# A change to a kernel

A Trainium2 kernel in Tile for eight cores. Each change is traced through the code before it is run; then its result is given, and at the end why.

## The inputs

From the reference program:

~~~python
kernel_name = 'mk_prb_d1_jaxref_r4_78d7f6'
_drawn_inputs = setup_float32
def setup_float32(seed: int=0):
    np.random.seed(seed)
    _w = jnp.asarray
    def _L0_attn_setup():
        import jax, jax.numpy as jnp
        import numpy as np
        D_MODEL = 256
        D_STATE = 16
        D_CONV = 4
        EXPAND = 2
        D_INNER = D_MODEL * EXPAND
        B_SZ = 2
        SEQ = 1024
        key = jax.random.key(0)
        ks = jax.random.split(key, 11)
        rn = lambda i, shape, scale=1.0: jax.random.normal(ks[i], shape, jnp.float32) * scale
        return {'x': rn(0, (B_SZ, SEQ, D_MODEL)), 'W_in': rn(1, (D_MODEL, D_INNER), D_MODEL ** (-0.5)), 'b_in': rn(2, (D_INNER,), 0.01), 'conv_w': rn(3, (D_INNER, 1, D_CONV), 0.1), 'conv_b': rn(4, (D_INNER,), 0.01), 'A': rn(5, (D_STATE, D_STATE), 0.1), 'Bp': rn(6, (D_STATE,)), 'Cp': rn(7, (D_STATE,)), 'Dp': rn(8, (1,)), 'W_out': rn(9, (D_INNER, D_MODEL), D_INNER ** (-0.5)), 'b_out': rn(10, (D_MODEL,), 0.01)}
    _L0_attn_in = _L0_attn_setup()
    def _L0_ffn_setup():
        import jax, jax.numpy as jnp
        import numpy as np
        NUM_HEADS = 16
        TOP_K = 2
        key = jax.random.key(0)
        ks = jax.random.split(key, 5)
        B, S, D, E = (4, 512, 256, 8)
        scale = 0.02
        return {'x': jax.random.normal(ks[0], (B, S, D), dtype=jnp.float32), 'W_qkv': jax.random.normal(ks[1], (D, 3 * D), dtype=jnp.float32) * scale, 'b_qkv': jnp.zeros((3 * D,), dtype=jnp.float32), 'W_gate': jax.random.normal(ks[2], (D, E), dtype=jnp.float32) * scale, 'b_gate': jnp.zeros((E,), dtype=jnp.float32), 'W_experts': jax.random.normal(ks[3], (E, D, D), dtype=jnp.float32) * scale, 'b_experts': jnp.zeros((E, D), dtype=jnp.float32)}
    _L0_ffn_in = _L0_ffn_setup()
    _d = {'L0_attn_x': _L0_attn_in['x'], 'L0_attn_W_in': _L0_attn_in['W_in'], 'L0_attn_b_in': _L0_attn_in['b_in'], 'L0_attn_conv_w': _L0_attn_in['conv_w'], 'L0_attn_conv_b': _L0_attn_in['conv_b'], 'L0_attn_A': _L0_attn_in['A'], 'L0_attn_Bp': _L0_attn_in['Bp'], 'L0_attn_Cp': _L0_attn_in['Cp'], 'L0_attn_Dp': _L0_attn_in['Dp'], 'L0_attn_W_out': _L0_attn_in['W_out'], 'L0_attn_b_out': _L0_attn_in['b_out'], 'L0_ffn_W_qkv': _L0_ffn_in['W_qkv'], 'L0_ffn_b_qkv': _L0_ffn_in['b_qkv'], 'L0_ffn_W_gate': _L0_ffn_in['W_gate'], 'L0_ffn_b_gate': _L0_ffn_in['b_gate'], 'L0_ffn_W_experts': _L0_ffn_in['W_experts'], 'L0_ffn_b_experts': _L0_ffn_in['b_experts']}
    _x0 = _d['L0_attn_x']
    _d['L0_attn_x'] = jax.random.normal(jax.random.fold_in(jax.random.key(0), 1), (8, 512, 256), dtype=_x0.dtype)
    del _x0
    return _d
def setup_float32(seed=0):
    import zlib
    import numpy as np
    out = dict(_drawn_inputs(seed))
    spreads = {'L0_ffn_b_qkv': (0.0, 0.1),
     'L0_ffn_b_gate': (0.0, 0.273),
     'L0_ffn_b_experts': (0.0, 0.361)}
    factors = {'L0_attn_b_in': 8.0, 'L0_attn_b_out': 6.082, 'L0_ffn_W_qkv': 4.433}
    for name, (base, spread) in spreads.items():
        noise = np.random.default_rng([zlib.crc32(name.encode()), seed]).standard_normal(out[name].shape)
        drawn = base * np.exp(spread * noise) if base else spread * noise
        out[name] = jnp.asarray(drawn.astype(out[name].dtype))
    for name, factor in factors.items():
        out[name] = (out[name] * factor).astype(out[name].dtype)
    return out
def setup_inputs():
    return {k: jnp.asarray(v).astype(jnp.bfloat16) for k, v in setup_float32(0).items()}
~~~

## The kernel

This version passes the check below.

~~~python
import concourse.bass as bass
import concourse.tile as tile
from concourse import mybir
from concourse.libnrt import PhysicalAddress, get_dma_mask_from_physical, logical_to_physical_core_id
BF = mybir.dt.bfloat16
F32 = mybir.dt.float32
ALU = mybir.AluOpType
AF = mybir.ActivationFunctionType
AX = mybir.AxisListType
ENG = mybir.EngineType
ALL = ("core_a", "core_b", "hbm")
def input_shard_spec():
    return {"L0_attn_x": (ALL, None, None)}
def kernel(tc: tile.TileContext, ins: dict, outs: list) -> None:
    nc = tc.nc
    with (
        tc.sbuf_pool(name="const", bufs=1) as cp,
        tc.sbuf_pool(name="work", bufs=2) as wp,
        tc.sbuf_pool(name="pt", bufs=14) as ptp,
        tc.psum_pool(name="sc", bufs=5) as scp,
        tc.psum_pool(name="mm", bufs=1) as mmp,
    ):
        with tc.manual_schedule(engines={ENG.PE, ENG.Activation, ENG.DVE, ENG.Pool, ENG.SP}):
            o_sb, every = _body(tc, nc, ins, cp, wp, ptp, scp, mmp)
            _gather(tc, nc, outs[0], o_sb, every)
def _gather(tc, nc, out, o_sb, every):
    ts = bass.ts
    with tc.collective(replica_groups=[list(range(8))], shared_outs=[e[:] for e in every], sems=4) as cc:
        for arm in tc.SwitchCoreId([ENG.Pool, ENG.SP], n=128):
            rank = arm.logical % 8
            base = arm.logical - rank
            dst = PhysicalAddress.from_phys(logical_to_physical_core_id(base))
            if rank == 0:
                cc.wait_entry_barrier(synchronizes=[e[:] for e in every])
                total = 0
                for r in range(1, 8):
                    m = get_dma_mask_from_physical(logical_to_physical_core_id(base + r), dst.phys)
                    total += bin(m).count("1")
                for s in range(4):
                    nc.sync.dma_start(out=out[0, ts(s, 128), :], in_=o_sb[s][:])
                    cc.wait_inc(cc.sems[s], total, acquire=[every[s][:]])
                    nc.sync.dma_start(out=out[1:8, ts(s, 128), :].rearrange("r p d -> p r d"), in_=every[s][:])
            else:
                mask = get_dma_mask_from_physical(int(arm) % 128, dst.phys)
                for s in range(4):
                    cc.remote_dma(every[s][:, rank - 1, :], o_sb[s][:], remote_sem=cc.sems[s],
                                  pid=dst.pnc, routing_id=dst.rid, dma_engine_mask=mask)
def _body(tc, nc, ins, cp, wp, ptp, scp, mmp):
    ts = bass.ts
    V, P, S, T = nc.vector, nc.gpsimd, nc.scalar, nc.tensor
    kp = nc.dram_tensor("kp_scratch", [1, 640], BF)
    cd = nc.dram_tensor("c_scratch", [32, 128], BF)
    x = ins["L0_attn_x"]
    x_sb = cp.tile([128, 4, 256], BF, name="x_sb")
    xv = x[0, :, :].rearrange("(s p) d -> p s d", p=128)
    nc.sync.dma_start(out=x_sb[:, 0:2, :], in_=xv[:, 0:2, :])
    nc.scalar.dma_start(out=x_sb[:, 2:4, :], in_=xv[:, 2:4, :])
    a_bf = cp.tile([16, 32], BF, name="a_bf")
    A = ins["L0_attn_A"]
    nc.scalar.dma_start(out=a_bf[:, 0:16], in_=A[:, :])
    nc.scalar.dma_start(out=a_bf[:, 16:32], in_=A[:, :].rearrange("i j -> j i"))
    wqkv = cp.tile([128, 2, 768], BF, name="wqkv")
    wv = ins["L0_ffn_W_qkv"][:, :].rearrange("(c p) n -> p c n", p=128)
    nc.sync.dma_start(out=wqkv[:, :, 0:512], in_=wv[:, :, 0:512])
    bq_bf = cp.tile([128, 6], BF, name="bq_bf")
    nc.sync.dma_start(out=bq_bf[:], in_=ins["L0_ffn_b_qkv"][:].rearrange("(c p) -> p c", p=128))
    bc_bf = cp.tile([16, 2], BF, name="bc_bf")
    nc.sync.dma_start(out=bc_bf[:, 0:1], in_=ins["L0_attn_Bp"][:].unsqueeze(1))
    nc.sync.dma_start(out=bc_bf[:, 1:2], in_=ins["L0_attn_Cp"][:].unsqueeze(1))
    nc.sync.dma_start(out=wqkv[:, :, 512:768], in_=wv[:, :, 512:768])
    wones = cp.tile([128, 512], BF, name="wones")
    V.memset(wones[:], 1.0)
    ones = wones[:, 0:128]
    dum = cp.tile([128, 1], F32, name="dum")
    V.memset(dum[:], 0.0)
    zk = cp.tile([1, 128], BF, name="zk")
    V.memset(zk[:], 0.0)
    eps = cp.tile([128, 1], F32, name="eps")
    V.memset(eps[:], 1e-5)
    S.activation(out=dum[:], in_=dum[:], func=AF.Sqrt)
    ident = cp.tile([128, 128], BF, name="ident")
    P.affine_select(out=ident[:], in_=ones, pattern=[[-1, 128]], base=0, channel_multiplier=1,
                    compare_op=ALU.is_equal, fill=0.0)
    wg = cp.tile([128, 2, 8], BF, name="wg")
    P.dma_start(out=wg[:], in_=ins["L0_ffn_W_gate"][:, :].rearrange("(c p) n -> p c n", p=128))
    bg = cp.tile([128, 8], BF, name="bg")
    P.dma_start(out=bg[:], in_=ins["L0_ffn_b_gate"][:].unsqueeze(0).broadcast_to([128, 8]))
    ones_f = cp.tile([128, 4, 2], F32, name="ones_f")
    P.memset(ones_f[:], 1.0)
    blk = cp.tile([128, 4, 2], F32, name="blk")
    P.affine_select(out=blk[:], in_=ones_f[:], pattern=[[-32, 4], [-16, 2]], base=0, channel_multiplier=1,
                    compare_op=ALU.is_ge, fill=0.0)
    P.affine_select(out=blk[:], in_=blk[:], pattern=[[32, 4], [16, 2]], base=15, channel_multiplier=-1,
                    compare_op=ALU.is_ge, fill=0.0)
    vext = cp.tile([128, 4, 16, 17], BF, name="vext")
    P.memset(vext[:, :, :, 16:17], 1.0)
    S0 = cp.tile([16, 32], F32, name="S0")
    X = cp.tile([16, 16], F32, name="Xall")
    Y = cp.tile([16, 32], F32, name="Yall")
    P.tensor_copy(out=X[:, 0:1], in_=bc_bf[:, 0:1])
    P.tensor_copy(out=Y[:, 0:1], in_=bc_bf[:, 1:2])
    nc.sync.dma_start(out=kp[0:1, 0:128], in_=zk[:])
    d_bf = cp.tile([1, 1], BF, name="d_bf")
    nc.sync.dma_start(out=d_bf[:], in_=ins["L0_attn_Dp"][:].unsqueeze(1))
    cw_bf = cp.tile([128, 4, 4], BF, name="cw_bf")
    nc.sync.dma_start(out=cw_bf[:], in_=ins["L0_attn_conv_w"][:, 0, :].rearrange("(c p) j -> p c j", p=128))
    cb_bf = cp.tile([128, 4, 2], BF, name="cb_bf")
    nc.sync.dma_start(out=cb_bf[:, :, 0], in_=ins["L0_attn_conv_b"][:].rearrange("(c p) -> p c", p=128))
    nc.sync.dma_start(out=cb_bf[:, :, 1], in_=ins["L0_attn_b_in"][:].rearrange("(c p) -> p c", p=128))
    win = cp.tile([128, 2, 512], BF, name="win")
    nc.sync.dma_start(out=win[:], in_=ins["L0_attn_W_in"][:, :].rearrange("(c p) n -> p c n", p=128))
    wex = cp.tile([128, 8, 2, 256], BF, name="wex")
    for e2 in range(2):
        nc.sync.dma_start(out=wex[:, ts(e2, 4), :, :],
                          in_=ins["L0_ffn_W_experts"][ts(e2, 4), :, :].rearrange("e (c p) n -> p e c n", p=128))
    wout = cp.tile([128, 4, 256], BF, name="wout")
    def general(shape, dt=F32, tag="gen"):
        return mmp.tile(shape, dt, name=tag, tag=tag)
    warm = general([128, 512], tag="acc")
    def dummy(n):
        for _ in range(n):
            T.matmul(warm[:, 0:256], lhsT=ones, rhs=wones[:, 0:256], start=True, stop=True)
    st = {"S": S0}
    def chain(step, copy=None):
        copy = copy or V.tensor_copy
        small = general([16, 64])
        sc_ = st["S"]
        PW, PT = sc_[:, 0:16], sc_[:, 16:32]
        if step < 8:
            T.matmul(small[:, 0:16], lhsT=PT, rhs=PW, start=True, stop=True)
            T.matmul(small[:, 16:32], lhsT=PW, rhs=PT, start=True, stop=True)
        n = 2 ** step if step < 4 else 2 ** (step - 4)
        if step < 4:
            T.matmul(small[:, 32:32 + n], lhsT=PT, rhs=X[:, 0:n], start=True, stop=True)
        else:
            T.matmul(small[:, 32:32 + n], lhsT=PW, rhs=Y[:, 0:n], start=True, stop=True)
        if step < 8:
            s2 = cp.tile([16, 32], F32, name=f"S{step + 1}")
            copy(out=s2[:], in_=small[:, 0:32])
            st["S"] = s2
        dst = X if step < 4 else Y
        copy(out=dst[:, n:2 * n], in_=small[:, 32:32 + n])
    dummy(18)
    st6 = cp.tile([128, 4, 6], F32, name="st6")
    mv = cp.tile([128, 4, 2], F32, name="mv")
    rstd = cp.tile([128, 4], F32, name="rstd")
    xn = cp.tile([128, 4, 256], BF, name="xn")
    xnT = cp.tile([128, 2, 512], BF, name="xnT")
    for h in range(2):
        for s in (2 * h, 2 * h + 1):
            V.bn_stats(out=st6[:, s, :], in_=x_sb[:, s, :])
        for s in (2 * h, 2 * h + 1):
            V.bn_aggr(out=mv[:, s, :], in_=st6[:, s, :])
        S.activation(out=rstd[:, ts(h, 2)], in_=mv[:, ts(h, 2), 1], func=AF.Sqrt, bias=eps[:])
    S.activation(out=dum[:], in_=dum[:], func=AF.Exp)
    S.activation(out=S0[:], in_=a_bf[:], func=AF.Tanh)
    for h in range(2):
        V.reciprocal(out=rstd[:, ts(h, 2)], in_=rstd[:, ts(h, 2)])
        for s in (2 * h, 2 * h + 1):
            V.tensor_scalar(out=xn[:, s, :], in0=x_sb[:, s, :], scalar1=mv[:, s, 0:1], scalar2=rstd[:, s:s + 1],
                            op0=ALU.subtract, op1=ALU.mult)
    for h in range(2):
        tp = scp.tile([128, 2, 2, 128], BF, name="tp", tag="sc")
        for si in range(2):
            for c in range(2):
                T.transpose(out=tp[:, c, si, :], in_=xn[:, h * 2 + si, ts(c, 128)], identity=ident[:])
        dummy(2 - h)
        V.tensor_copy(out=xnT[:, :, ts(h, 256)], in_=tp[:].rearrange("p c s t -> p c (s t)"))
    mk = cp.tile([128, 2], F32, name="mk")
    bq = cp.tile([128, 6], F32, name="bq")
    V.tensor_reduce(out=mk[:], in_=blk[:].rearrange("p g e -> p e g"), axis=AX.X, op=ALU.add)
    V.tensor_copy(out=bq[:], in_=bq_bf[:])
    qT = [cp.tile([128, 512], BF, name=f"qT{m}") for m in range(2)]
    kT = [[cp.tile([128, 512], BF, name=f"kT{m}{e}") for e in range(2)] for m in range(2)]
    qk_ps = {}
    def qk_mm(m):
        ps = qk_ps[m] = (general([128, 512], tag=("gen", "acc")[m]), general([128, 512], tag=("moe", "gen")[m]))
        for h in range(2):
            for w in (1, 0):
                for c in range(2):
                    T.matmul(ps[w][:, ts(h, 256)], lhsT=wqkv[:, c, w * 256 + m * 128:w * 256 + (m + 1) * 128],
                             rhs=xnT[:, c, ts(h, 256)], start=(c == 0), stop=(c == 1))
    def k_evac(m, e):
        V.tensor_scalar(out=kT[m][e][:], in0=qk_ps[m][1][:], scalar1=bq[:, 2 + m:3 + m],
                        scalar2=mk[:, e:e + 1], op0=ALU.add, op1=ALU.mult)
    t_att = cp.tile([128, 4, 256], F32, name="t_att")
    pts = {}
    def batch(k):
        s, m, e = k // 4, (k // 2) % 2, k % 2
        units = [scp.tile([128, 4, 128], F32, name="s_ps", tag="sc") for _ in range(4)]
        for kt in range(4):
            for r in range(4):
                T.matmul(units[r][:, kt, :], lhsT=kT[m][e][32 * r:32 * r + 32, ts(kt, 128)],
                         rhs=qT[m][32 * r:32 * r + 32, ts(s, 128)], start=True, stop=True)
        for r in range(4):
            pt = ptp.tile([128, 4, 128], BF, name="pt")
            S.activation(out=pt[:], in_=units[r][:], func=AF.Exp, scale=0.25)
            pts[4 * k + r] = pt
    def pv(i):
        s, m = i // 2, i % 2
        acc = general([128, 8, 17], tag="acc")
        for e in range(2):
            for r in range(4):
                pt = pts.pop(8 * i + 4 * e + r)
                hl = 2 * r + e
                for kt in range(4):
                    T.matmul(acc[:, hl, :], lhsT=pt[:, kt, :], rhs=vext[:, kt, m * 8 + hl, :],
                             start=(kt == 0), stop=(kt == 3))
        rc = wp.tile([128, 8], F32, name="rc")
        V.reciprocal(out=rc[:], in_=acc[:, :, 16])
        V.tensor_tensor(out=t_att[:, s, ts(m, 128)].rearrange("p (h d) -> p h d", d=16),
                        in0=acc[:, :, 0:16], in1=rc[:].unsqueeze(2).to_broadcast([128, 8, 16]), op=ALU.mult)
    tasks = []
    def task(cost, slot=0):
        def deco(f):
            tasks.append((cost, slot, f))
            return f
        return deco
    qk_mm(0)
    S.activation(out=qT[0][:], in_=qk_ps[0][0][:], func=AF.Identity, bias=bq[:, 0:1])
    k_evac(0, 0)
    k_evac(0, 1)
    chain(0)
    batch(0)
    cbc = cp.tile([128, 8, 512], BF, name="cbc")
    xc = [[cp.tile([128, 2, 256], BF, name=f"xc{h}{e}") for e in range(8)] for h in range(2)]
    g = cp.tile([128, 4, 8], F32, name="g")
    gm = cp.tile([128, 4, 8], F32, name="gm")
    gi = cp.tile([128, 4, 8], mybir.dt.uint32, name="gi")
    gf = cp.tile([128, 4, 2], F32, name="gf")
    ge = cp.tile([128, 4, 8], F32, name="ge")
    sel = cp.tile([128, 4, 2, 8], F32, name="sel")
    gs = cp.tile([128, 4], F32, name="gs")
    cmb = cp.tile([128, 8, 4], BF, name="cmb")
    io_i = cp.tile([128, 8], mybir.dt.int32, name="io_i")
    io_f = cp.tile([128, 8], F32, name="io_f")
    P.iota(io_i[:], pattern=[[1, 8]], base=0, channel_multiplier=0)
    P.tensor_copy(out=io_f[:], in_=io_i[:])
    lg_ps = general([128, 4, 8], tag="moe")
    lg = lg_ps[:]
    for s in range(4):
        for c in range(2):
            T.matmul(lg[:, s, :], lhsT=xnT[:, c, ts(s, 128)], rhs=wg[:, c, :], start=(c == 0), stop=(c == 1))
    V.tensor_tensor(out=g[:], in0=lg, in1=bg[:].unsqueeze(1).to_broadcast([128, 4, 8]), op=ALU.add)
    for s in range(4):
        V.max(out=gm[:, s, :], in_=g[:, s, :])
    V.tensor_tensor(out=ge[:], in0=g[:], in1=gm[:, :, 0:1].to_broadcast([128, 4, 8]), op=ALU.subtract)
    S.activation(out=ge[:], in_=ge[:], func=AF.Exp)
    for s in range(4):
        V.max_index(out=gi[:, s, :], in_max=gm[:, s, :], in_values=g[:, s, :])
    qk_mm(1)
    V.tensor_scalar(out=qT[1][:], in0=qk_ps[1][0][:], scalar1=bq[:, 1:2], scalar2=None, op0=ALU.add)
    k_evac(1, 0)
    V.tensor_copy(out=gf[:], in_=gi[:, :, 0:2])
    V.tensor_tensor(out=sel[:], in0=gf[:].unsqueeze(3).to_broadcast([128, 4, 2, 8]),
                    in1=io_f[:].unsqueeze(1).unsqueeze(1).to_broadcast([128, 4, 2, 8]), op=ALU.is_equal)
    V.tensor_reduce(out=gs[:], in_=ge[:], axis=AX.X, op=ALU.add)
    V.reciprocal(out=gs[:], in_=gs[:])
    V.tensor_tensor(out=ge[:], in0=ge[:], in1=gs[:].unsqueeze(2).to_broadcast([128, 4, 8]), op=ALU.mult)
    V.tensor_tensor(out=sel[:, :, 0, :], in0=sel[:, :, 0, :], in1=sel[:, :, 1, :], op=ALU.add)
    V.tensor_tensor(out=cmb[:].rearrange("p e s -> p s e"), in0=ge[:], in1=sel[:, :, 0, :], op=ALU.mult)
    k_evac(1, 1)
    brow = cp.tile([128, 256], BF, name="brow")
    cT = cp.tile([128, 512], BF, name="cT")
    upad = cp.tile([128, 4, 520], BF, name="upad")
    P.memset(upad[:, :, 0:8], 0.0)
    P.memset(brow[:], 0.0)
    P.memset(cT[:], 0.0)
    P.memset(cT[0:32, :], 1.0)
    jrev = cp.tile([128, 128], BF, name="jrev")
    P.affine_select(out=jrev[:], in_=ones, pattern=[[1, 128]], base=-127, channel_multiplier=1,
                    compare_op=ALU.is_equal, fill=0.0)
    nc.sync.dma_start(out=brow[0:8, :], in_=ins["L0_ffn_b_experts"][:, :])
    nc.sync.dma_start(out=brow[8:9, :], in_=ins["L0_attn_b_out"][:].unsqueeze(0))
    nc.sync.dma_start(out=brow[9:10, :], in_=ins["L0_ffn_b_qkv"][512:768].unsqueeze(0))
    cw = cp.tile([128, 4, 4], F32, name="cw")
    cb = cp.tile([128, 4, 2], F32, name="cb")
    @task(0.15, 1)
    def _():
        cps = general([32, 128], BF, tag="moe")
        T.transpose(out=cps[:], in_=cmb[:].rearrange("p e s -> p (e s)"), identity=ident[:])
        csb = cp.tile([32, 128], BF, name="csb")
        V.tensor_copy(out=csb[:], in_=cps[:])
        nc.sync.dma_start(out=cd[:, :], in_=csb[:])
        nc.sync.dma_start(out=cbc[:].rearrange("p e t -> p (e t)"),
                          in_=cd[:, :].rearrange("r t -> (r t)").unsqueeze(0).broadcast_to([128, 4096]))
        nc.sync.dma_start(out=cT[0:8, :], in_=cd[:, :].rearrange("(e s) t -> e (s t)", e=8))
        nc.sync.dma_start(out=wout[:], in_=ins["L0_attn_W_out"][:, :].rearrange("(c p) n -> p c n", p=128))
        V.tensor_copy(out=cw[:], in_=cw_bf[:])
        V.tensor_copy(out=cb[:], in_=cb_bf[:])
    def v_task(s2):
        ps = general([128, 2, 256])
        for si in range(2):
            for c in range(2):
                T.matmul(ps[:, si, :], lhsT=xnT[:, c, ts(s2 * 2 + si, 128)], rhs=wqkv[:, c, 512:768],
                         start=(c == 0), stop=(c == 1))
        V.tensor_copy(out=vext[:, 2 * s2:2 * s2 + 2, :, 0:16], in_=ps[:].rearrange("p s (h d) -> p s h d", d=16))
    yc = {}
    vc = [cp.tile([128, 512], BF, name=f"vc{c}") for c in range(4)]
    vn = cp.tile([128, 4, 512], BF, name="vn")
    def u_task(c):
        ps = general([128, 512])
        for k in range(2):
            T.matmul(ps[:], lhsT=win[:, k, ts(c, 128)], rhs=xnT[:, k, :], start=(k == 0), stop=(k == 1))
        V.tensor_scalar(out=upad[:, c, 8:520], in0=ps[:], scalar1=cb[:, c, 1:2], scalar2=None, op0=ALU.add)
    def conv(c, eng, steps):
        if 0 in steps:
            yc[c] = wp.tile([128, 512], F32, name="yconv" if eng is V else "yconvp")
        y = yc[c]
        if 0 in steps:
            eng.tensor_scalar(out=y[:], in0=upad[:, c, 5:517], scalar1=cw[:, c, 0:1], scalar2=cb[:, c, 0:1],
                              op0=ALU.mult, op1=ALU.add)
        for j in range(1, 4):
            if j not in steps:
                continue
            if eng is P:
                t = wp.tile([128, 512], F32, name="tconv")
                P.tensor_scalar(out=t[:], in0=upad[:, c, 5 + j:517 + j], scalar1=cw[:, c, j:j + 1], scalar2=1.0,
                                op0=ALU.mult, op1=ALU.mult)
                P.tensor_tensor(out=y[:] if j < 3 else vc[c][:], in0=t[:], in1=y[:], op=ALU.add)
                continue
            eng.scalar_tensor_tensor(out=y[:] if j < 3 else vc[c][:], in0=upad[:, c, 5 + j:517 + j],
                                   scalar=cw[:, c, j:j + 1], in1=y[:], op0=ALU.mult, op1=ALU.add)
    def tr_task(c):
        ps = general([128, 4, 128], BF)
        for a in range(4):
            T.transpose(out=ps[:, a, :], in_=vc[c][:, ts(a, 128)], identity=ident[:])
        V.tensor_copy(out=vn[:, :, ts(c, 128)], in_=ps[:])
    G = cp.tile([128, 512], BF, name="G")
    def kfin():
        small = general([32, 16])
        T.matmul(small[:], lhsT=Y[:], rhs=X[:], start=True, stop=True)
        kf = cp.tile([32, 16], F32, name="kf")
        V.tensor_copy(out=kf[:], in_=small[:])
        P.tensor_tensor(out=kf[0:1, 0:1], in0=kf[0:1, 0:1], in1=d_bf[:], op=ALU.add)
        kb = cp.tile([32, 16], BF, name="kb")
        P.tensor_scalar(out=kb[:], in0=kf[:], scalar1=0.5, scalar2=1.0, op0=ALU.mult, op1=ALU.mult)
        nc.sync.dma_start(out=kp[0:1, 128:640].rearrange("a (j i) -> (a j) i", i=16), in_=kb[:])
        hk = cp.tile([128, 512], BF, name="hk")
        src = kp[0:1, 0:512]
        nc.sync.dma_start(out=hk[:], in_=bass.AP(tensor=src.tensor, offset=1, ap=[[1, 128], [1, 512]]))
        st["hk"] = hk
    def g_task():
        gps = general([128, 512])
        T.matmul(gps[:], lhsT=jrev[:], rhs=st["hk"][:], start=True, stop=True)
        V.tensor_copy(out=G[:], in_=gps[:])
    yT = [cp.tile([128, 512], BF, name=f"yT{c}") for c in range(4)]
    def z_task(c):
        ps = general([128, 512])
        for a in range(4):
            T.matmul(ps[:, 128 * a:512], lhsT=vn[:, a, ts(c, 128)], rhs=G[:, 0:512 - 128 * a],
                     start=(a == 0), stop=(a == 3), skip_group_check=True)
        th = wp.tile([128, 512], F32, name="th")
        S.activation(out=th[:], in_=ps[:], func=AF.Tanh)
        V.scalar_tensor_tensor(out=yT[c][:], in0=th[:], scalar=1.0, in1=ps[:], op0=ALU.add, op1=ALU.mult)
    base = [cp.tile([128, 256], F32, name=f"base{s}") for s in range(4)]
    def moe_mul(h, e, eng):
        eng.tensor_tensor(out=xc[h][e][:], in0=xnT[:, :, ts(h, 256)],
                          in1=cbc[:, e, ts(h, 256)].unsqueeze(1).to_broadcast([128, 2, 256]), op=ALU.mult)
    mo = {}
    def moe_mm(s, part, last):
        if part == 0:
            mo[s] = general([128, 256], tag="moe")
        half = mo[s][:]
        h, si = s // 2, s % 2
        if part == 0:
            T.matmul(half, lhsT=cT[:, ts(s, 128)], rhs=brow[:], start=True, stop=False, skip_group_check=True)
        for e in range(4 * part, 4 * part + 4):
            for c in range(2):
                T.matmul(half, lhsT=xc[h][e][:, c, ts(si, 128)], rhs=wex[:, e, c, :], start=False,
                         stop=(last and e == 7 and c == 1), skip_group_check=True)
        if last and part == 1:
            V.tensor_tensor(out=base[s][:], in0=half, in1=x_sb[:, s, :], op=ALU.add)
    def wout_mm(s, accumulate):
        half = (mo[s] if accumulate else general([128, 256], tag="moe"))[:]
        for c in range(4):
            T.matmul(half, lhsT=yT[c][:, ts(s, 128)], rhs=wout[:, c, :], start=(c == 0 and not accumulate),
                     stop=(c == 3), skip_group_check=True)
        V.tensor_tensor(out=base[s][:], in0=half, in1=x_sb[:, s, :] if accumulate else base[s][:], op=ALU.add)
    o_sb = [cp.tile([128, 256], BF, name=f"o_sb{s}") for s in range(4)]
    every = [cp.tile([128, 7, 256], BF, name=f"every{s}") for s in range(4)]
    def final(s):
        V.tensor_tensor(out=o_sb[s][:], in0=t_att[:, s, :], in1=base[s][:], op=ALU.add)
    task(0.2, 1)(lambda: chain(1))
    task(0.55, 1)(lambda: v_task(0))
    task(0.2, 1)(lambda: chain(2))
    task(0.55, 1)(lambda: u_task(0))
    task(0.2, 1)(lambda: conv(0, V, (0, 1, 2)))
    task(0.2, 2)(lambda: chain(3))
    task(0.55, 2)(lambda: v_task(1))
    task(0.2, 2)(lambda: chain(4))
    task(0.55, 2)(lambda: u_task(1))
    task(0.2, 2)(lambda: conv(1, P, (0, 1, 2, 3)))
    task(0.2, 2)(lambda: chain(5))
    task(0.2, 2)(lambda: conv(0, V, (3,)))
    task(0.55, 3)(lambda: u_task(2))
    task(0.2, 3)(lambda: chain(6))
    task(0.2, 3)(lambda: conv(2, V, (0, 1)))
    task(0.2, 3)(lambda: chain(7))
    task(0.2, 3)(lambda: conv(2, V, (2, 3)))
    task(0.2, 4)(lambda: chain(8))
    task(0.55, 4)(lambda: u_task(3))
    task(0.2, 4)(lambda: conv(3, V, (0,)))
    task(0.2, 4)(lambda: kfin())
    task(0.2, 4)(lambda: conv(3, V, (1, 2, 3)))
    task(0.3, 5)(lambda: tr_task(2))
    def muls(h, es, eng):
        for e in es:
            moe_mul(h, e, eng)
    task(0.0, 5)(lambda: muls(0, range(0, 4), V))
    task(0.0, 6)(lambda: (muls(0, range(4, 6), P), muls(0, range(6, 8), V)))
    task(0.3, 6)(lambda: tr_task(3))
    task(0.3, 6)(lambda: tr_task(0))
    task(1.2, 6)(lambda: moe_mm(0, 0, True))
    task(0.3, 7)(lambda: tr_task(1))
    task(0.3, 7)(lambda: g_task())
    task(1.1, 7)(lambda: moe_mm(0, 1, True))
    task(0.0, 8)(lambda: muls(1, range(0, 8), P))
    task(0.7, 8)(lambda: z_task(2))
    task(1.2, 8)(lambda: moe_mm(1, 0, True))
    task(0.7, 9)(lambda: z_task(3))
    task(1.1, 9)(lambda: moe_mm(1, 1, True))
    task(0.7, 10)(lambda: z_task(0))
    task(1.2, 10)(lambda: moe_mm(2, 0, False))
    task(0.7, 11)(lambda: z_task(1))
    task(1.1, 11)(lambda: moe_mm(2, 1, False))
    task(0.5, 12)(lambda: wout_mm(2, True))
    task(0.5, 12)(lambda: wout_mm(0, False))
    task(0.5, 13)(lambda: wout_mm(1, False))
    task(0.0, 13)(lambda: (final(0), final(1)))
    task(1.2, 13)(lambda: moe_mm(3, 0, False))
    task(1.1, 14)(lambda: moe_mm(3, 1, False))
    task(0.5, 15)(lambda: wout_mm(3, True))
    run = 0
    done_pv = 0
    tasks.sort(key=lambda t: t[1])
    for k in range(1, 16):
        batch(k)
        if k >= 3 and k % 2 == 1:
            pv(done_pv)
            done_pv += 1
        while run < len(tasks) and tasks[run][1] <= k:
            tasks[run][2]()
            run += 1
    final(2)
    pv(done_pv)
    final(3)
    return o_sb, every
~~~

## The check

Each version is built for the chip and then run in the instruction-level simulator with its race detector on. The run must end, and the outputs must be finite and agree with the reference within bounds. A version can fail by a data race, a semaphore race, a deadlock, NaN or inf, wrong values, a read of memory that it has not written, or a refusal by the build. The simulator fills memory that was never written with NaN and refuses most reads of bytes that still belong to an earlier tile. Tile gives a tile its slot at its first write; tiles of one tag take their slots in the order in which the code first writes them, while other ready work may be reordered; a deadlock over slots is found when the kernel is built.

## Change 1, to the kernel above

~~~diff
--- before.py
+++ after.py
@@ -121,9 +121,8 @@
         for _ in range(n):
             T.matmul(warm[:, 0:256], lhsT=ones, rhs=wones[:, 0:256], start=True, stop=True)
     st = {"S": S0}
-    def chain(step, copy=None):
-        copy = copy or V.tensor_copy
-        small = general([16, 64])
+    def chain(step, tag="acc"):
+        small = general([16, 64], tag=tag)
         sc_ = st["S"]
         PW, PT = sc_[:, 0:16], sc_[:, 16:32]
         if step < 8:
@@ -136,10 +135,10 @@
             T.matmul(small[:, 32:32 + n], lhsT=PW, rhs=Y[:, 0:n], start=True, stop=True)
         if step < 8:
             s2 = cp.tile([16, 32], F32, name=f"S{step + 1}")
-            copy(out=s2[:], in_=small[:, 0:32])
+            V.tensor_copy(out=s2[:], in_=small[:, 0:32])
             st["S"] = s2
         dst = X if step < 4 else Y
-        copy(out=dst[:, n:2 * n], in_=small[:, 32:32 + n])
+        V.tensor_copy(out=dst[:, n:2 * n], in_=small[:, 32:32 + n])
     dummy(18)
     st6 = cp.tile([128, 4, 6], F32, name="st6")
     mv = cp.tile([128, 4, 2], F32, name="mv")
@@ -174,7 +173,7 @@
     kT = [[cp.tile([128, 512], BF, name=f"kT{m}{e}") for e in range(2)] for m in range(2)]
     qk_ps = {}
     def qk_mm(m):
-        ps = qk_ps[m] = (general([128, 512], tag=("gen", "acc")[m]), general([128, 512], tag=("moe", "gen")[m]))
+        ps = qk_ps[m] = (general([128, 512], tag="gen"), general([128, 512], tag="moe"))
         for h in range(2):
             for w in (1, 0):
                 for c in range(2):
@@ -216,12 +215,6 @@
             tasks.append((cost, slot, f))
             return f
         return deco
-    qk_mm(0)
-    S.activation(out=qT[0][:], in_=qk_ps[0][0][:], func=AF.Identity, bias=bq[:, 0:1])
-    k_evac(0, 0)
-    k_evac(0, 1)
-    chain(0)
-    batch(0)
     cbc = cp.tile([128, 8, 512], BF, name="cbc")
     xc = [[cp.tile([128, 2, 256], BF, name=f"xc{h}{e}") for e in range(8)] for h in range(2)]
     g = cp.tile([128, 4, 8], F32, name="g")
@@ -236,21 +229,30 @@
     io_f = cp.tile([128, 8], F32, name="io_f")
     P.iota(io_i[:], pattern=[[1, 8]], base=0, channel_multiplier=0)
     P.tensor_copy(out=io_f[:], in_=io_i[:])
-    lg_ps = general([128, 4, 8], tag="moe")
-    lg = lg_ps[:]
+    qk_mm(0)
+    S.activation(out=qT[0][:], in_=qk_ps[0][0][:], func=AF.Identity, bias=bq[:, 0:1])
+    k_evac(0, 0)
+    chain(0)
+    batch(0)
+    k_evac(0, 1)
+    lg = general([128, 4, 8])
     for s in range(4):
         for c in range(2):
             T.matmul(lg[:, s, :], lhsT=xnT[:, c, ts(s, 128)], rhs=wg[:, c, :], start=(c == 0), stop=(c == 1))
-    V.tensor_tensor(out=g[:], in0=lg, in1=bg[:].unsqueeze(1).to_broadcast([128, 4, 8]), op=ALU.add)
+    V.tensor_tensor(out=g[:], in0=lg[:], in1=bg[:].unsqueeze(1).to_broadcast([128, 4, 8]), op=ALU.add)
+    chain(1)
     for s in range(4):
         V.max(out=gm[:, s, :], in_=g[:, s, :])
     V.tensor_tensor(out=ge[:], in0=g[:], in1=gm[:, :, 0:1].to_broadcast([128, 4, 8]), op=ALU.subtract)
     S.activation(out=ge[:], in_=ge[:], func=AF.Exp)
+    qk_mm(1)
+    chain(2)
+    S.activation(out=qT[1][:], in_=qk_ps[1][0][:], func=AF.Identity, bias=bq[:, 1:2])
+    k_evac(1, 0)
+    batch(1)
+    chain(3)
     for s in range(4):
         V.max_index(out=gi[:, s, :], in_max=gm[:, s, :], in_values=g[:, s, :])
-    qk_mm(1)
-    V.tensor_scalar(out=qT[1][:], in0=qk_ps[1][0][:], scalar1=bq[:, 1:2], scalar2=None, op0=ALU.add)
-    k_evac(1, 0)
     V.tensor_copy(out=gf[:], in_=gi[:, :, 0:2])
     V.tensor_tensor(out=sel[:], in0=gf[:].unsqueeze(3).to_broadcast([128, 4, 2, 8]),
                     in1=io_f[:].unsqueeze(1).unsqueeze(1).to_broadcast([128, 4, 2, 8]), op=ALU.is_equal)
@@ -259,7 +261,6 @@
     V.tensor_tensor(out=ge[:], in0=ge[:], in1=gs[:].unsqueeze(2).to_broadcast([128, 4, 8]), op=ALU.mult)
     V.tensor_tensor(out=sel[:, :, 0, :], in0=sel[:, :, 0, :], in1=sel[:, :, 1, :], op=ALU.add)
     V.tensor_tensor(out=cmb[:].rearrange("p e s -> p s e"), in0=ge[:], in1=sel[:, :, 0, :], op=ALU.mult)
-    k_evac(1, 1)
     brow = cp.tile([128, 256], BF, name="brow")
     cT = cp.tile([128, 512], BF, name="cT")
     upad = cp.tile([128, 4, 520], BF, name="upad")
@@ -275,9 +276,10 @@
     nc.sync.dma_start(out=brow[9:10, :], in_=ins["L0_ffn_b_qkv"][512:768].unsqueeze(0))
     cw = cp.tile([128, 4, 4], F32, name="cw")
     cb = cp.tile([128, 4, 2], F32, name="cb")
-    @task(0.15, 1)
-    def _():
-        cps = general([32, 128], BF, tag="moe")
+    V.tensor_copy(out=cb[:], in_=cb_bf[:])
+    V.tensor_copy(out=cw[:], in_=cw_bf[:])
+    def c_task():
+        cps = general([32, 128], BF)
         T.transpose(out=cps[:], in_=cmb[:].rearrange("p e s -> p (e s)"), identity=ident[:])
         csb = cp.tile([32, 128], BF, name="csb")
         V.tensor_copy(out=csb[:], in_=cps[:])
@@ -286,10 +288,8 @@
                           in_=cd[:, :].rearrange("r t -> (r t)").unsqueeze(0).broadcast_to([128, 4096]))
         nc.sync.dma_start(out=cT[0:8, :], in_=cd[:, :].rearrange("(e s) t -> e (s t)", e=8))
         nc.sync.dma_start(out=wout[:], in_=ins["L0_attn_W_out"][:, :].rearrange("(c p) n -> p c n", p=128))
-        V.tensor_copy(out=cw[:], in_=cw_bf[:])
-        V.tensor_copy(out=cb[:], in_=cb_bf[:])
     def v_task(s2):
-        ps = general([128, 2, 256])
+        ps = general([128, 2, 256], tag="moe")
         for si in range(2):
             for c in range(2):
                 T.matmul(ps[:, si, :], lhsT=xnT[:, c, ts(s2 * 2 + si, 128)], rhs=wqkv[:, c, 512:768],
@@ -302,7 +302,10 @@
         ps = general([128, 512])
         for k in range(2):
             T.matmul(ps[:], lhsT=win[:, k, ts(c, 128)], rhs=xnT[:, k, :], start=(k == 0), stop=(k == 1))
-        V.tensor_scalar(out=upad[:, c, 8:520], in0=ps[:], scalar1=cb[:, c, 1:2], scalar2=None, op0=ALU.add)
+        if c < 2:
+            S.activation(out=upad[:, c, 8:520], in_=ps[:], func=AF.Identity, bias=cb[:, c, 1:2])
+        else:
+            V.tensor_scalar(out=upad[:, c, 8:520], in0=ps[:], scalar1=cb[:, c, 1:2], scalar2=None, op0=ALU.add)
     def conv(c, eng, steps):
         if 0 in steps:
             yc[c] = wp.tile([128, 512], F32, name="yconv" if eng is V else "yconvp")
@@ -328,7 +331,7 @@
         V.tensor_copy(out=vn[:, :, ts(c, 128)], in_=ps[:])
     G = cp.tile([128, 512], BF, name="G")
     def kfin():
-        small = general([32, 16])
+        small = general([32, 16], tag="moe")
         T.matmul(small[:], lhsT=Y[:], rhs=X[:], start=True, stop=True)
         kf = cp.tile([32, 16], F32, name="kf")
         V.tensor_copy(out=kf[:], in_=small[:])
@@ -381,61 +384,34 @@
     every = [cp.tile([128, 7, 256], BF, name=f"every{s}") for s in range(4)]
     def final(s):
         V.tensor_tensor(out=o_sb[s][:], in0=t_att[:, s, :], in1=base[s][:], op=ALU.add)
-    task(0.2, 1)(lambda: chain(1))
-    task(0.55, 1)(lambda: v_task(0))
-    task(0.2, 1)(lambda: chain(2))
-    task(0.55, 1)(lambda: u_task(0))
-    task(0.2, 1)(lambda: conv(0, V, (0, 1, 2)))
-    task(0.2, 2)(lambda: chain(3))
-    task(0.55, 2)(lambda: v_task(1))
-    task(0.2, 2)(lambda: chain(4))
-    task(0.55, 2)(lambda: u_task(1))
-    task(0.2, 2)(lambda: conv(1, P, (0, 1, 2, 3)))
-    task(0.2, 2)(lambda: chain(5))
-    task(0.2, 2)(lambda: conv(0, V, (3,)))
-    task(0.55, 3)(lambda: u_task(2))
-    task(0.2, 3)(lambda: chain(6))
-    task(0.2, 3)(lambda: conv(2, V, (0, 1)))
-    task(0.2, 3)(lambda: chain(7))
-    task(0.2, 3)(lambda: conv(2, V, (2, 3)))
-    task(0.2, 4)(lambda: chain(8))
-    task(0.55, 4)(lambda: u_task(3))
-    task(0.2, 4)(lambda: conv(3, V, (0,)))
-    task(0.2, 4)(lambda: kfin())
-    task(0.2, 4)(lambda: conv(3, V, (1, 2, 3)))
-    task(0.3, 5)(lambda: tr_task(2))
     def muls(h, es, eng):
         for e in es:
             moe_mul(h, e, eng)
-    task(0.0, 5)(lambda: muls(0, range(0, 4), V))
-    task(0.0, 6)(lambda: (muls(0, range(4, 6), P), muls(0, range(6, 8), V)))
-    task(0.3, 6)(lambda: tr_task(3))
-    task(0.3, 6)(lambda: tr_task(0))
-    task(1.2, 6)(lambda: moe_mm(0, 0, True))
-    task(0.3, 7)(lambda: tr_task(1))
-    task(0.3, 7)(lambda: g_task())
-    task(1.1, 7)(lambda: moe_mm(0, 1, True))
-    task(0.0, 8)(lambda: muls(1, range(0, 8), P))
-    task(0.7, 8)(lambda: z_task(2))
-    task(1.2, 8)(lambda: moe_mm(1, 0, True))
-    task(0.7, 9)(lambda: z_task(3))
-    task(1.1, 9)(lambda: moe_mm(1, 1, True))
-    task(0.7, 10)(lambda: z_task(0))
-    task(1.2, 10)(lambda: moe_mm(2, 0, False))
-    task(0.7, 11)(lambda: z_task(1))
-    task(1.1, 11)(lambda: moe_mm(2, 1, False))
-    task(0.5, 12)(lambda: wout_mm(2, True))
-    task(0.5, 12)(lambda: wout_mm(0, False))
-    task(0.5, 13)(lambda: wout_mm(1, False))
-    task(0.0, 13)(lambda: (final(0), final(1)))
-    task(1.2, 13)(lambda: moe_mm(3, 0, False))
-    task(1.1, 14)(lambda: moe_mm(3, 1, False))
-    task(0.5, 15)(lambda: wout_mm(3, True))
+    def seq(slot, *fs):
+        for f in fs:
+            task(0, slot)(f)
+    seq(1, lambda: chain(4), c_task, lambda: u_task(0), lambda: conv(0, P, range(4)), lambda: k_evac(1, 1),
+        lambda: chain(5))
+    seq(2, lambda: u_task(1), lambda: v_task(0), lambda: chain(6), lambda: conv(1, P, range(4)), lambda: v_task(1),
+        lambda: chain(7))
+    seq(3, lambda: u_task(2), lambda: chain(8, "moe"))
+    seq(4, kfin, lambda: u_task(3), lambda: conv(2, V, range(4)))
+    seq(5, lambda: conv(3, V, range(4)))
+    seq(6, lambda: tr_task(2), lambda: muls(0, range(8), V), g_task)
+    seq(7, lambda: moe_mm(0, 0, True), lambda: tr_task(3), lambda: tr_task(0))
+    seq(8, lambda: z_task(2), lambda: moe_mm(0, 1, True))
+    seq(9, lambda: muls(1, range(0, 8), P), lambda: tr_task(1), lambda: moe_mm(1, 0, True), lambda: z_task(3))
+    seq(10, lambda: z_task(0), lambda: moe_mm(1, 1, True))
+    seq(11, lambda: z_task(1), lambda: moe_mm(2, 0, False))
+    seq(12, lambda: moe_mm(2, 1, False), lambda: wout_mm(2, True), lambda: wout_mm(0, False))
+    seq(13, lambda: wout_mm(1, False), lambda: (final(0), final(1)), lambda: moe_mm(3, 0, False))
+    seq(14, lambda: moe_mm(3, 1, False), lambda: wout_mm(3, True))
     run = 0
     done_pv = 0
     tasks.sort(key=lambda t: t[1])
     for k in range(1, 16):
-        batch(k)
+        if k > 1:
+            batch(k)
         if k >= 3 and k % 2 == 1:
             pv(done_pv)
             done_pv += 1
~~~

### Trace

1. Hunks, in order.
- `chain` takes a `tag` (default `"acc"`), drops `copy`, and evacuates on `V`.
- `qk_mm` uses tags `gen` (q) and `moe` (k) for both m.
- `qk_mm(0)`, its evacuations, `chain(0)` and `batch(0)` move below `P.iota`; `k_evac(0, 1)` moves after `batch(0)`.
- `lg` moves from `moe` to `gen`. `chain(1)` to `chain(3)` and `batch(1)` go inline; qT[1] is now evacuated by ACT.
- `k_evac(1, 1)` moves into slot 1. The `cb` and `cw` copies come earlier.
- The first task becomes `c_task`, with a `gen` tile.
- `v_task` and `kfin` move to `moe`. `u_task(0)` and `u_task(1)` evacuate on ACT.
- The task list is rewritten with `seq`, and the loop skips `batch(1)`.

2. PSUM space. `sc` has 5 buffers; `mm` has one for each of `gen`, `acc`, `moe`: 8 banks of 2 KiB. No tag is added, and each tile is at most 512 fp32. It fits. No SBUF tile is added either.

3. Tag `acc` (one slot). Can a new tile's first write precede the last access of the old one?
- Order: `warm` (dummies end in the transpose loop), chains 0 to 7, then pv(0) to pv(7).
- chain(7) ends slot 2, before pv(0) at k=3.
- Each chain reads its tile by `V.tensor_copy` before the next begins, and pv reads `acc` in its own body.
- chain(8) is in slot 3 with `"moe"`. No overlap.

4. Tag `gen`. Order: q(0), lg, q(1), cps, u(0), u(1), u(2), u(3), tr(2), g, tr(3), tr(0), z(2), tr(1), z(3), z(0), z(1).
- q(0) is read by the qT[0] activation before lg is written.
- lg is read by the `V.tensor_tensor` into `g` before `qk_mm(1)`.
- q(1) is read by the qT[1] activation, ahead of `c_task`.
- Every later tile is read within its own task, so each release comes earlier in program order.

5. Tag `moe`. Order: k(0), k(1), v(0), v(1), chain(8), kfin, mo[0], mo[1], mo[2], wout(0), wout(1), mo[3].
- Is k(0) still needed at `qk_mm(1)`? Its last reader, `k_evac(0, 1)`, is written before lg.
- Is k(1) still needed when v_task(0) writes? `k_evac(1, 1)` is in slot 1 and v_task(0) in slot 2. Nothing in slot 1 takes `moe`: c_task and u_task(0) use `gen`, chains 4 and 5 use `acc`.
- mo[0] lives over slots 7 and 8, among `tr_task` and `z_task`, which are `gen`. mo[1] lives over 9 and 10.
- mo[2] lives over 11 and 12 and ends in `wout_mm(2, True)`, ahead of `wout_mm(0, False)`.
- mo[3] lives over 13 and 14. No interleaving.

6. Does the `pt` ring (14 slots) close a cycle? batch(0) and batch(1) fill pts 0 to 7, batch(2) fills 8 to 11, batch(3) 12 to 15.
- pts 14 and 15 need pts 0 and 1, which pv(0) reads after batch(3). So ACT waits on a PE instruction later in program order.
- Before that, PE needs batch(3)'s units, freed by ACT on batch(2); the `acc` slot, freed by V after chain(7); and vext, from V after v_task(0) and v_task(1) in slot 2. None needs ACT beyond pt 13.
- New ACT work (u_task(0), u_task(1)) sits in slots 1 and 2, ahead of batch(3) on ACT.
- Middle trip, k=9: batch(9) writes pts 36 to 39, needing 22 to 25; 24 and 25 go free in pv(3). pv(3) needs pts 24 to 31, already written, and `acc`, freed by V after pv(2).
- V ahead of pv(3) waits on z_task(2)'s tanh, which ACT has before batch(9). tr_task(1), whose `gen` slot waits on z(2), is after pv(3) on PE.
- Last trip, k=15: pts 60 to 63 need 46 to 49; 48 and 49 go free in pv(6) of that trip. No cycle.

7. `sc` ring. tp takes 2 tiles, then 4 units per batch over 5 slots. batch(1) needs early units of batch(0), released by ACT exps ahead of it. V's chain(3) copies wait for PE after batch(1), which needs only kT[0][1] and qT[0], both written earlier. It closes.

8. Is every kT and qT written before its batch?
- batch(0) needs kT[0][0] and qT[0]; batch(1) needs kT[0][1], from `k_evac(0, 1)`.
- batch(2) needs kT[1][0] and qT[1], inline. batch(3) needs kT[1][1], from slot 1 at k=1.
- `if k > 1` prevents a second batch(1); without it `pts[4..7]` would be overwritten.

9. Chain values. Steps run 0,1,2,3 inline, 4,5 in slot 1, 6,7 in slot 2, 8 in slot 3.
- Step 0 writes X[:,1:2], step 3 writes X[:,8:16], step 4 writes Y[:,1:2], step 8 writes Y[:,16:32].
- Step 8 reads `small[:, 32:48]`, which it has just written. kfin in slot 4 then has all of X and Y.
- Three start/stop matmuls share a bank at disjoint columns. By the Trainium skill's PSUM page `first_mm` clears bits, not data, and each group is one matmul, so earlier columns survive.

10. Is ge's in-place exp ordered? V subtracts into `ge`, ACT exps it, and `V.tensor_reduce` comes later. V ops put between touch other tiles. `max_index` reads gm and g, which nothing rewrites. ACT has batch(0)'s exps before this one, and those wait on no later V work.

11. ACT evacuations. `S.activation(out=upad[:, c, 8:520], in_=ps[:], func=AF.Identity, bias=cb[:, c, 1:2])` reads PSUM, which ScalarE may do, writes SBUF, and has an fp32 [128,1] bias.
- cb is written by the earlier V copy from cb_bf, whose two columns are both loaded by DMA. The result is the same sum.
- The qT[1] form with `bias=bq[:, 1:2]` is equally legal.

12. conv(0) on Pool. `eng is P` takes the scale-and-add branch, with SBUF operands only, so GpSimd's lack of a PSUM port does not matter.
- upad columns 0:8 are memset by P and 8:520 written by ACT; the reads span 5 to 519.
- `yconvp` holds conv(0) and conv(1) in two buffers. `0 in range(4)` and `j not in steps` work on a range.

13. Consumers in the late slots.
- tr(2) in slot 6 follows conv(2) in slot 4; tr(3) in slot 7 follows conv(3) in slot 5; tr(0) follows conv(0).
- tr(1) in slot 9 precedes z_task(1) in slot 11. g_task in slot 6 follows kfin, which sets `st["hk"]` and loads `hk`.
- cbc comes from c_task in slot 1 and feeds the muls of slot 6. xc[0] feeds slots 7 to 10; xc[1], from P in slot 9, is used from slot 11.
- All four yT are ready before slot 12, and wout is loaded in c_task.
- final(0) and final(1) in slot 13 need pv(0) to pv(3), done by k=9. final(2) needs pv(5), k=13.
- Slots end at 14, so all tasks run.

14. c_task's DMAs wait on csb, from V; the SP loads V needs before it (bq_bf, cw_bf and cb_bf among them) were issued earlier on SP. The cd write and reads keep their order and are only moved as a block. `_gather` is untouched.

15. Weighing. No fault was found. The riskiest new access is v_task(0) taking the `moe` slot of the deferred k(1); `lambda: k_evac(1, 1)` in slot 1 closes it. Next is the forward wait of the `pt` ring, closed in step 6. The forecast is that the version passes.

Verdict before the run: it passes the check (chance of passing: 90 in 100).

### Result

The version passed the check.

## Why change 1 passed

A near version deadlocked:

~~~text
concourse.bass_interp.DeadlockException: Deadlock detected!
Tile gen_444 (needed by I-445, InstMatmult from kernel.py::283) is waiting for a slot of tag 'gen' (without tag= or offset=, a tile's tag is its name) of pool 'mm' (bufs=1); all of that tag's slots are held by gen_335.
If the tiles on a line above must be live at the same time, raise bufs= for their tag or give some of them another tag.
Core 0, ins I-447, InstTensorCopy from kernel.py::285 deadlocked waiting for instruction I-445, InstMatmult from kernel.py::283 to complete in instruction I-447
[cut]
~~~

From that version to this one:

~~~diff
--- before.py
+++ after.py
@@ -174,5 +174,5 @@
     qk_ps = {}
     def qk_mm(m):
-        ps = qk_ps[m] = (general([128, 512], tag=("gen", "acc")[m]), general([128, 512], tag=("moe", "gen")[m]))
+        ps = qk_ps[m] = (general([128, 512], tag="gen"), general([128, 512], tag="moe"))
         for h in range(2):
             for w in (1, 0):
~~~

The weak place is the deferred evacuation of the m=1 k tile. Change 1 moves `k_evac(1, 1)` into slot 1, after `c_task` and `lambda: u_task(0)`, which both take tag `gen` (`cps = general([32, 128], BF)`). Each tag of `mm` has one slot, so k(1) may not sit in `gen`. The line `general([128, 512], tag="moe")` in `qk_mm` puts it in `moe`, which nothing takes between `qk_mm(1)` and `v_task(0)` in slot 2. The q tile does sit in `gen`, but the inline qT[1] activation reads it before `c_task`.

The near version gave k(1) `("moe", "gen")[m]`, that is `gen`. Its message has I-445 waiting for a `gen` slot held by gen_335, and the copy I-447 waiting for I-445. In that version `gen` is first written by q(0), lg, k(1) and then `cps`, so gen_335 is k(1). Counted from the diffs, lines 283 and 285 are the transpose into `cps` (I-445) and the copy into `csb` (I-447). That copy stands before `k_evac(1, 1)` on the Vector engine, so the slot's release lies behind a copy that waits for the very instruction that needs the slot.

The kernel before change 1 had the same tags in `qk_mm`. There `k_evac(1, 1)` stood inline before every task and `cps` used `moe`. The one-slot rule comes from `bufs=1` and the message; the order comes from the code.

The trace in hindsight. The forecast was right. Step 5 decided it: it asks whether k(1) is still needed when `moe` is next taken, and finds that slot 1 uses only `gen` and `acc` before `k_evac(1, 1)`. Step 4 closes the other half, since q(1) is read before `c_task`. Step 15 ranks v_task(0) taking k(1)'s slot as the riskiest access; the near run fails over the same deferred k(1), though at `cps` in `gen`. The recount of the `acc`, `gen` and `moe` orders, of the `pt` ring (pts 14 and 15 need 0 and 1; 36 to 39 need 22 to 25; 60 to 63 need 46 to 49) and of the pv trips agrees. The pass settles the forward waits of step 6 for the build and the simulator only; no chip run is shown.

To carry over. When a PSUM tile's last read is moved later past other tasks, list every tile of its tag first written in between; with one buffer per tag, any such tile whose reader precedes that last read on the same engine, with that engine's order fixed by `manual_schedule`, closes a cycle.
